# A change to a kernel

A Trainium2 kernel in raw Bass. Each change is traced through the code before it is run; then its result is given, and at the end why.

## The inputs

From the reference program:

~~~python
kernel_name = 'mk_decoder_preln_d2_seqx_r8_9c5384'
~~~

The reference program's inputs, by name, type and shape:

~~~text
x: float32 [16, 56, 256]
ctx_1024: float32 [16, 1500, 128]
L0_attn_Wq: float32 [256, 256]
L0_attn_bq: float32 [256]
L0_attn_Wk: float32 [256, 256]
L0_attn_bk: float32 [256]
L0_attn_Wv: float32 [256, 256]
L0_attn_bv: float32 [256]
L0_attn_Wo: float32 [256, 256]
L0_attn_bo: float32 [256]
L0_attn_alibi_slopes: float32 [16]
L0_xattn_Wq: float32 [256, 2048]
L0_xattn_Wk: float32 [128, 2048]
L0_xattn_Wv: float32 [128, 2048]
L0_xattn_Wo: float32 [2048, 256]
L0_xattn_gq: float32 [128]
L0_xattn_gk: float32 [128]
L0_ffn_factors: float32 [8, 256, 256]
L0_ffn_bias: float32 [256]
L1_attn_W_Q: float32 [256, 256]
L1_attn_W_K: float32 [128, 256]
L1_attn_W_V: float32 [128, 256]
L1_attn_W_O: float32 [256, 256]
L1_xattn_Wq: float32 [256, 256]
L1_xattn_bq: float32 [256]
L1_xattn_Wk: float32 [128, 256]
L1_xattn_bk: float32 [256]
L1_xattn_Wv: float32 [128, 256]
L1_xattn_bv: float32 [256]
L1_xattn_Wkv_dca: float32 [128, 512]
L1_xattn_bkv_dca: float32 [512]
L1_xattn_qn_w: float32 [16]
L1_xattn_qn_b: float32 [16]
L1_xattn_kn_w: float32 [16]
L1_xattn_kn_b: float32 [16]
L1_xattn_kn_dca_w: float32 [16]
L1_xattn_kn_dca_b: float32 [16]
L1_xattn_Wo: float32 [256, 256]
L1_xattn_bo: float32 [256]
L1_ffn_gate_w: float32 [16, 256]
L1_ffn_w1: float32 [16, 64, 256]
L1_ffn_w2: float32 [16, 256, 64]
L1_ffn_w3: float32 [16, 64, 256]
L1_ffn_ws_gate: float32 [256, 256]
L1_ffn_ws_up: float32 [256, 256]
L1_ffn_ws_down: float32 [256, 256]
L1_ffn_shared_gate_w: float32 [1, 256]
~~~

## The kernel

This version passes the check below. Parts that the changes do not touch are left out, as marked.

~~~python
from contextlib import ExitStack
import numpy as np
import concourse.bass as bass
from concourse import mybir
from concourse.alu_op_type import AluOpType as ALU
ACT = mybir.ActivationFunctionType
AX = mybir.AxisListType
F32 = mybir.dt.float32
F32R = mybir.dt.float32r
U32 = mybir.dt.uint32
P = 128
B, S, D = 16, 56, 256
R = 2 * S
NT = B // 2
G = 2
SL = 64
H, HD = 16, 16
HM = 8
KC = D // P
W = HM * S
C = 1500
CD = 128
CR = 125
CT = C // CR
NDCA = 16
# ... lines 26 to 29 left out
CHUNK = 3
# ... lines 31 to 36 left out
RING, GROUP = 16, 4
SPLIT, KEY = 3, 6
# ... lines 39 to 41 left out
LAST = SUMS_AT + 3
NARROW = range(3, 8)
Q_BANKS, K_BANKS = (1, 5), (2, 0)
# ... lines 45 to 51 stand in the diff
QW = 4 * S
class Step:
    def __init__(self, sem, n=1):
        self.sem, self.n = sem, n
    def credit(self, eng):
        eng.sem_inc(self.sem, CREDIT * self.n)
    def done(self, index):
# ... lines 59 to 64 stand in the diff
    return CR if layer == 0 else min(CR, C - NDCA - t * CR)
def at_first(b):
    return isinstance(b, int) and b == 0
# ... lines 68 to 72 left out
def batch_at(first, u, lag):
    at = tile_at(first, u, lag)
    return at[0] if at and at[1] == 0 else None
# ... lines 76 to 82 left out
class Buffers:
    def __init__(self, T, PT, va, Km, qT, Z, mx, rc, cx, cT):
        self.T, self.PT, self.va, self.Km, self.qT = T, PT, va, Km, qT
        self.Z, self.mx, self.rc, self.cx, self.cT = Z, mx, rc, cx, cT
def build(nc, a, out):
    ctx = ExitStack()
    with ctx:
# ... lines 90 to 94 left out
        def step(name, n=1):
            s = Step(sem(name), n)
            by_engine[name.split("_")[0]].append(s)
            return s
        PS = ctx.enter_context(nc.psum_tensor("PS", [P, 8, 512], F32))
        x = sb("x", [P, NT, D])
        ident = sb("ident", [P, P])
# ... lines 102 to 115 left out
        keyT = sb("keyT", [P, 3, KC, CR])
# ... lines 117 to 137 left out
        def region(start, size):
            used[start] = 0
            def take(*shape):
                n = int(np.prod(shape))
                at = start + used[start]
# ... lines 143 to 184 left out
        wo_x1 = take(KC, D)
# ... lines 186 to 202 left out
        DCA = Buffers(NDCA, pT_dca, dca_values, take(G, 2, KC, HM * NDCA), take(G, KC, S + SL),
# ... lines 204 to 233 left out
        cxT = take(C)
        cxn = take(CT, CD)
        take = region(M0 + 4 * H * S, KC * D)
        un = take(QW)
# ... lines 238 to 278 left out
        sp_vo, sp_xs = sem("sp_vo"), sem("sp_xs")
# ... lines 280 to 285 left out
        pool_init = sem("pool_init")
# ... lines 287 to 289 left out
        dve_x = step("dve_x")
# ... lines 291 to 304 left out
        pe_cT, act_cT = step("pe_cT"), step("act_cT")
# ... lines 306 to 310 left out
        sp_cxT = [step(f"sp_cxT{c}", 16) for c in range(CT // CHUNK)]
        sp_cxn = [step(f"sp_cxn{c}", 16) for c in range(CT // CHUNK)]
        act_whi, dve_wlo = sem("act_whi"), sem("dve_wlo")
        act_chi, dve_clo, act_qhi, dve_qlo = step("act_chi"), step("dve_clo"), step("act_qhi", 2), step("dve_qlo", 2)
# ... lines 315 to 327 left out
        act_q1, dve_q1m, dve_kmd = step("act_q1"), step("dve_q1m", 2), step("dve_kmd", 2)
        act_yh, pe_vd, dve_vd = sem("act_yh"), sem("pe_vd"), sem("dve_vd")
# ... lines 330 to 341 left out
        def loop(eng, start, end):
            return nc.Fori(start, end, 1, engines=bass.OrderedEngineSet([eng.engine]), hint_back_edge=True)
        block = ctx.enter_context(nc.Block())
        @block.sync
        def _(sp):
# ... lines 347 to 349 left out
            for dst, name in ((ident, "ident"), (wq0, "wq0"), (wk0, "wk0"), (wv0, "wv0"), (bqk0, "bqk0")):
# ... lines 351 to 359 left out
            def context(X):
                def part(b, c):
                    span = slice(c * CHUNK * CR, (c + 1) * CHUNK * CR)
                    sp.dma_start(cxT[:, span], a["ctxT"][b, :, span]).then_inc(sp_cxT[c].sem, 16)
                def part_rows(b, c):
                    span = slice(c * CHUNK * CR, (c + 1) * CHUNK * CR)
                    sp.dma_start(cxn[0:CR, c * CHUNK:(c + 1) * CHUNK, :],
                                 a["ctx"][b, span, :].rearrange("(t r) c -> r t c", r=CR)).then_inc(sp_cxn[c].sem, 16)
                def next_part(b, c):
                    wait(sp, act_chi, (X * B + b - 1) * (CT // CHUNK) + c)
                    wait(sp, dve_clo, (X * B + b - 1) * (CT // CHUNK) + c)
                    part(b, c)
                def next_rows(b, c):
                    wait(sp, pe_pv, (X * B + b - 1) * CT + CHUNK * c + CHUNK - 1)
                    part_rows(b, c)
                def parts(b, rows):
                    for c in range(CT // CHUNK):
# ... lines 377 to 385 stand in the diff
                parts(1, False)
                with loop(sp, 2, B - 1) as b:
                    parts(b, True)
                if X == 0:
                    for c in range(CT // CHUNK):
                        next_rows(B - 2, c)
                    for c in range(CT // CHUNK - 1):
                        next_rows(B - 1, c)
                    sp.wait_ge(sp_vo, 16)
                    for n in range(RING - CT):
                        last = (B - 1) * CT - (RING - CT) + n
                        if n == RING - CT - 1:
                            next_rows(B - 1, CT // CHUNK - 1)
                        wait(sp, pe_pv, last)
                        wait(sp, dve_sum, last)
                        at = slice(n * 2 * W, (n + 1) * 2 * W)
                        sp.dma_start(v_flat[:, at], vo_out[:, at]).then_inc(sp_vo, 16)
# ... lines 403 to 408 left out
            for dst, name in ((wq_x1, "wq_x1"), (wkv_d, "wkv_d"), (wo_x1, "wo_x1"), (ydT, "ydT"),
# ... lines 410 to 414 left out
                sp.dma_start(dst, a[name]).then_inc(sp_w1, 16)
            wait(sp, pe_y, NT + 2 * ROWS_AT[3] + 1)
            sp.dma_start(wop_a, a["wop_x1"][:, 0:3]).then_inc(sp_wop, 16)
# ... lines 418 to 423 stand in the diff
            sp.wait_ge(sp_xs, 16)
            wait(sp, pe_pv, (2 * B - 1) * CT - 1)
            sp.dma_start(x[0:R, :, :].rearrange("p j d -> p (j d)"), x_out).then_inc(sp_xs, 16)
# ... lines 427 to 429 left out
            for j in range(1, NT, G):
                wait(sp, dve_x, 6 * NT + j)
# ... lines 432 to 434 left out
        def _(pe):
            for s in by_engine["pe"]:
                s.credit(pe)
            def norm_T(js, L, bank=0):
                for g, j in enumerate(js):
                    wait(pe, dve_xn, L + j)
                    wait(pe, act_xT, L + j - 1)
                    for k in range(KC):
                        ins = pe.transpose(PS[:, bank, k * R:(k + 1) * R], xn[0:R, g, k * P:(k + 1) * P],
                                           ident[0:R, 0:R])
                    ins.then_inc(pe_xT.sem, 1)
            def project(left, right, row, bank, ready=None, first=0):
                y = PS[0:R, bank, first:first + D]
                if row is not None:
                    at = slice(32 * row, 32 * row + 1)
                    pe.matmul(y, ones[at, 0:R], rows[at, :], start=True, stop=False)
                if ready is not None:
                    wait(pe, *ready)
                for n, (le, ri) in enumerate(zip(left, right)):
                    ins = pe.matmul(y, le, ri, start=(row is None and n == 0), stop=(n == len(left) - 1))
                ins.then_inc(pe_y.sem, 1)
            def self_scores(js, U, J, ready):
                for g, j in enumerate(js):
                    for s, n in ready:
                        wait(pe, s, n + j)
                    wait(pe, act_cT, U + j - G)
                    wait(pe, dve_x, J + j - G)
# ... lines 462 to 477 left out
            def self_probabilities_T(js, U, ready):
                for g, j in enumerate(js):
                    wait(pe, *ready(j))
                    for n in range(2):
                        for p in range(4):
                            h = 2 * (4 * n + p)
                            ins = pe.transpose(PS[:, S_BANKS[g][n], p * P:(p + 1) * P],
                                               SA.Z[:, g, h:h + 2, :].rearrange("p h t -> p (h t)"), ident[:, :])
# ... lines 486 to 496 left out
            def context_out(js, U, V, wout, row):
# ... lines 498 to 502 left out
                for g, j in enumerate(js):
                    project([V.cT[:, g, k] for k in range(KC)], [wout[:, k, :] for k in range(KC)], row, S_BANKS[g][0],
                            ready=(act_cT, U + j))
            pe.wait_ge(sp_w0, 16 * 16)
            pe.wait_ge(pool_init, 7)
# ... lines 508 to 551 left out
            def context_part(X, b, t):
                if t % CHUNK == 0:
                    wait(pe, act_chi, (X * B + b) * (CT // CHUNK) + t // CHUNK)
                    wait(pe, dve_clo, (X * B + b) * (CT // CHUNK) + t // CHUNK)
            def tile_of(t, n_rows):
                return [c[:, t * CR:t * CR + n_rows] for c in (c_hi, c_lo)]
# ... lines 558 to 562 left out
            def keys(b, t, half):
                context_part(0, b, t)
                for n in (0, 1) if half == 0 else (2, 3):
# ... lines 566 to 573 left out
                    three_passes(PS[0:CR, key_bank(t, n), :], tile_of(t, CR), [w[:, n * 512:(n + 1) * 512] for w in (w_hi, w_lo)])\
                        .then_inc(pe_kp.sem, 1)
            def scores(b, t, k):
                K = b * CT + t
                wait(pe, dve_t, K - 1)
                for m in range(2):
                    if t == 0:
                        pe.wait_ge(dve_qlo.sem, dve_qlo.done(b) - 1 + m)
                    ins = three_passes(PS[0:CR, 2 + m, 0:W], tile_of(t, CR), (q_hi[:, m, :], q_lo[:, m, :]))
                ins.then_inc(pe_sx.sem, 1)
            def keys_1(b, t):
# ... lines 585 to 588 left out
                bank = t % 2
                three_passes(PS[0:n_rows, bank, :], tile_of(t, n_rows), (w_hi[:, 0:2 * D], w_lo[:, 0:2 * D]))
                pe.matmul(PS[0:n_rows, bank, 0:D], b_sel[:, 0:n_rows], b_rows, start=False, stop=True, skip_group_check=True)\
                    .then_inc(pe_k1.sem, 1)
            def keys_1T(b, t):
# ... lines 594 to 596 left out
                for m in range(KC):
                    ins = pe.transpose(PS[:, 5, m * CR:m * CR + n_rows],
                                       centred(t)[0:n_rows, m * P:(m + 1) * P], ident[0:n_rows, 0:n_rows])
                ins.then_inc(pe_k1T.sem, 1)
            def scores_1(b, t):
# ... lines 602 to 607 stand in the diff
                ins.then_inc(pe_sx.sem, 1)
            def weighted_values(b, t, k):
                K = (B + b) * CT + t
                p, odd = score_tile(1, k), k // CT % 2
# ... lines 612 to 617 stand in the diff
                    for j in range(4):
                        h = 4 * r + j
                        ins = pe.matmul(PS[32 * j:32 * j + HV, 4, r * S:(r + 1) * S], value_tile(odd, t)[0:n_rows, h, :],
# ... lines 621 to 623 left out
            def sums_to_heads(b):
# ... lines 625 to 627 left out
                pe.matmul(PS[:, 6, 0:QW], zsel[:, :], un, start=True, stop=True).then_inc(pe_zs.sem, 1)
            def weighted_context(b, t, k):
                if t % CHUNK == 0:
                    wait(pe, sp_cxn[t // CHUNK], b)
# ... lines 632 to 635 left out
                for m in range(2):
                    ins = pe.matmul(PS[:, 4 + m, 0:W], cxn[0:CR, t, :], p[0:CR, m * W:(m + 1) * W],
                                    start=(t == 0), stop=(t == CT - 1))
                ins.then_inc(pe_pv.sem, 1)
            def maxima_T(X, b):
# ... lines 641 to 646 left out
                for q in range(7):
                    ins = pe.transpose(PS[:, 6 + q // 4, (q % 4) * CR:(q % 4 + 1) * CR], Mx[0:CR, q * P:(q + 1) * P],
                                       ident[0:CR, 0:CR])
                ins.then_inc(pe_mT.sem, 1)
            def to_all_partitions(col, done):
                for m, chunks in enumerate((range(0, 4), range(4, 7))):
                    if col is mcol:
# ... lines 654 to 656 left out
                    for q in chunks:
                        ins = pe.matmul(PS[:, 6 + m, q % 4 * P:(q % 4 + 1) * P], col[:, q:q + 1].broadcast_to([P, P]), ident[:, :],
                                        start=True, stop=True, skip_group_check=True)
                    ins.then_inc(done[0].sem, 1)
            def sum_columns(b):
# ... lines 662 to 664 left out
                for q in range(7):
                    ins = pe.matmul(PS[:, 7, 4 * CR + q:4 * CR + q + 1], Zs[0:CR, q * P:(q + 1) * P], ones[0:CR, 0:1],
                                    start=True, stop=True, skip_group_check=True)
                ins.then_inc(pe_zc.sem, 1)
            def output_rows(j):
# ... lines 670 to 673 left out
                if s:
                    wait(pe, dve_x, NT + 2 * ROWS_AT[s - 1] + g)
                ot = OTe[j // 3] if j < 4 else OTs[:, g]
                project([ot[:, h, :] for h in range(H)], [vo[:, h, :] for h in range(H)], None, 2 + g)
            def cross_attention(X):
                def slot(first, u):
                    key, score, value = (tile_at(first, u, lag) for lag in (KEY, SCORE, PV))
                    turn, spread, summed, shared = (batch_at(first, u, lag) for lag in (TURN, TURN + 1, SUMS_AT, SUMS_AT + 1))
                    if key and X == 0:
                        keys(key[0], key[1], 0)
                    elif key:
                        keys_1(key[0], key[1])
                    if value:
                        (weighted_context, weighted_values)[X](*value)
                    if X == 1 and tile_at(first, u, KEY + 2):
                        keys_1T(*tile_at(first, u, KEY + 2)[:2])
                    if X == 1 and turn is not None:
                        maxima_T(1, turn)
                    if spread is not None:
                        to_all_partitions(mcol, (pe_mb, X * B + spread))
                    if X == 0 and summed is not None:
                        sum_columns(summed)
                    if X == 0 and shared is not None:
                        to_all_partitions(zcol, (pe_zb, shared))
                    if key and X == 0:
                        keys(key[0], key[1], 1)
                    if score and X == 0:
                        scores(*score)
                    elif score:
                        scores_1(*score[:2])
                    if X == 0 and turn is not None:
                        maxima_T(0, turn)
                    if X == 1 and shared is not None:
                        sums_to_heads(shared)
                    if X == 0 and isinstance(first, int) and first == B and u in EARLY:
                        if EARLY[u] == 0:
                            pe.wait_ge(sp_vo, 16 + 16 * (RING - CT))
# ... lines 711 to 719 stand in the diff
            wait(pe, dve_x, NT - 1)
            value_output(P, wvT_x0, wo_x0, 0)
            pe.wait_ge(dve_setup, 2)
# ... lines 723 to 731 left out
            def query_T(k4):
# ... lines 733 to 735 left out
                for h in range(4):
                    ins = pe.transpose(PS[:, 5 + n % 2, h * R:(h + 1) * R], qn_a[0:R, 4 * n + h, :], ident[0:R, 0:R])
# ... lines 738 to 746 left out
            def next_norm_T(j):
                wait(pe, dve_xn, NT + j)
                wait(pe, act_xT, NT + j - 1)
                for k in range(KC):
                    ins = pe.transpose(PS[:, 0, k * R:(k + 1) * R], xn[0:R, j % G, k * P:(k + 1) * P], ident[0:R, 0:R])
# ... lines 752 to 764 left out
            def mixed(s):
                for g, j in enumerate((G * s, G * s + 1)):
                    wait(pe, act_xT, 2 * NT + (2 if s == 3 else 0) + j)
                    if s:
                        wait(pe, dve_x, NT + 2 * MIX_AT[s - 1] + g)
                    project([xT_mix[:, g, k] for k in range(KC)], [fmix[:, k, :] for k in range(KC)], 1, (4, 7)[g])
            def dca_value_heads(n):
# ... lines 772 to 776 left out
                ins.then_inc(pe_vd, 1)
# ... lines 778 to 818 left out
            for n in range(2):
# ... lines 820 to 822 left out
                for m in range(KC):
                    ins = pe.transpose(PS[:, 1, m * P:(m + 1) * P], kd[:, n, m * P:(m + 1) * P], ident[:, :])
# ... lines 825 to 828 left out
            wait(pe, dve_x, NT + 2 * ROWS_AT[3] + 1)
            front_1((0, 1), True)
            norm_T((6, 7), 2 * NT + 2, bank=3)
            mixed(3)
            wait(pe, dve_x, 3 * NT - 1)
# ... lines 834 to 841 left out
            def dca_queries_T(js):
                for g, j in enumerate(js):
                    wait(pe, dve_q1n, j)
                    for k in range(KC):
                        ins = pe.transpose(PS[:, Q_BANKS[g], k * R:(k + 1) * R], qs[0:R, g, k * P:(k + 1) * P], ident[0:R, 0:R])
# ... lines 847 to 863 left out
            with loop(pe, 0, NT // G - 1) as i:
                tiles(i, True)
            tiles(NT // G - 1, False)
            def dca_scores(js):
                for g, j in enumerate(js):
                    wait(pe, act_q1, j)
                    wait(pe, dve_kmd, j)
                    wait(pe, dve_x, 4 * NT + (j if j < G else j - 2 * G) - G)
                    for b in range(2):
                        for m in range(KC):
                            at = m * HM * NDCA
                            ins = pe.matmul(PS[SL * b:SL * b + SL, S_BANKS[g][0], at:at + HM * NDCA],
                                            DCA.qT[:, g, m, S * b:S * b + SL], DCA.Km[:, g, b, m], start=True, stop=True,
                                            skip_group_check=True)
# ... lines 878 to 885 stand in the diff
                    wait(pe, act_cT, 2 * NT + j - G)
                    for m in range(KC):
                        ins = pe.transpose(PS[:, S_BANKS[g][1], m * P:(m + 1) * P], DCA.Z[:, g, m * P:(m + 1) * P], ident[:, :])
                    ins.then_inc(pe_pTd.sem, 1)
            def dca_weighted(js):
                for g, j in enumerate(js):
                    wait(pe, act_pTd, j)
                    for b in range(2):
                        for m in range(KC):
                            ins = pe.matmul(PS[SL * b:SL * b + SL, S_BANKS[g][0], m * HM * HV:(m + 1) * HM * HV],
                                            DCA.PT[:, g, m, SL * b:SL * b + SL], DCA.va[:, 2 * j + b, m, :],
                                            start=True, stop=True, skip_group_check=True)
                    ins.then_inc(pe_o.sem, 1)
            def dca_context_T(js):
                for g, j in enumerate(js):
                    wait(pe, dve_cx, 2 * NT + j)
                    for k in range(KC):
                        ins = pe.transpose(PS[:, S_BANKS[g][1], k * P:(k + 1) * P], DCA.cx[:, g, k * P:(k + 1) * P], ident[:, :])
                    ins.then_inc(pe_cT.sem, 1)
            for i in range(NT // G):
                js, after = pair(i), pair(i + 1)
                if after:
                    dca_queries(after)
# ... lines 909 to 912 left out
                if pair(i + 2):
                    if i > 0:
                        wait(pe, dve_x, 4 * NT + js[0] - 1)
                    norm_T(pair(i + 2), 4 * NT)
                dca_weighted(js)
                dca_context_T(js)
# ... lines 919 to 930 stand in the diff
                wait(pe, dve_ot, B + 2 * j + 1)
                wait(pe, dve_x, 5 * NT + j - 2)
                project([Qall[:, 2 * j, 0, r * R:(r + 1) * R] for r in range(4)], wop_x1, None, 2 + j % 2)
            pe.wait_ge(sp_moe, 3 * 16)
            wait(pe, dve_x, 6 * NT - 1)
            def expert_norm_T(j):
                wait(pe, dve_xn, 5 * NT + j)
                wait(pe, act_xT, 5 * NT + j - 1)
                wait(pe, dve_x, 6 * NT + j - 3)
                for k in range(KC):
                    ins = pe.transpose(PS[:, 0, k * R:(k + 1) * R], xn[0:R, j % G, k * P:(k + 1) * P], ident[0:R, 0:R])
# ... lines 942 to 957 left out
            def hidden_T(j):
                wait(pe, dve_h, j)
                for n in range(3):
                    if n == 0:
                        wait(pe, act_xT, 5 * NT + min(j + 2, NT - 1))
                        wait(pe, dve_x, 6 * NT + j - 1)
# ... lines 964 to 967 left out
                    for c in range(4 * n, min(4 * n + 4, FA // P)):
                        ins = pe.transpose(PS[:, 7 if n == 1 else 0, (c % 4) * R:(c % 4 + 1) * R],
                                           hm[0:R, j % G, c * P:(c + 1) * P], ident[0:R, 0:R])
                    ins.then_inc(pe_hT.sem, 1)
            def experts_out(j):
                wait(pe, act_hT, j)
                project([hT[:, j % G, c] for c in range(FA // P)], [w2[:, c, :] for c in range(FA // P)], None, 0)
# ... lines 975 to 986 left out
        def _(act):
            for s in by_engine["act"]:
                s.credit(act)
            def norm_T(js, L, to=xT, bank=0):
# ... lines 991 to 994 left out
            def self_values(js, U, pairs):
                for g, j in enumerate(js):
                    wait(act, pe_v, U + j)
                    for e in range(2):
                        at = slice(SL * e, SL * e + S)
# ... lines 1000 to 1016 left out
            def context_out(js, U, V, bias):
                for g, j in enumerate(js):
# ... lines 1019 to 1021 left out
                    if bias is not None:
                        act.activation(to[:, 0], c[:, 0], ACT.Identity, bias=bias[:, 0:1])
                        act.activation(to[:, 1], c[:, 1], ACT.Identity, bias=bias[:, 1:2]).then_inc(act_cT.sem, 1)
                    else:
                        act.copy(to, c).then_inc(act_cT.sem, 1)
            act.wait_ge(pool_init, 7)
# ... lines 1028 to 1033 left out
            def tiles(i, more):
                js = [i * G + g for g in range(G)]
                after = [j + G for j in js]
                self_values(js, 0, PAIRS)
                if more:
                    norm_T(after, 0)
# ... lines 1040 to 1042 left out
                if more:
                    queries_0(after)
# ... lines 1045 to 1048 left out
            with loop(act, 0, NT // G - 1) as i:
# ... lines 1050 to 1056 left out
            def squares(b, t, half):
                K = b * CT + t
                for n in (0, 1) if half == 0 else (2, 3):
                    wait(act, pe_kp, K * 4 + n)
                    if n in SUMMED[t]:
                        i = sum(SUMS[:t]) + SUMMED[t].index(n)
                        wait(act, dve_ss, b * sum(SUMS) + i - 2)
                        act.activation(sqr[0:CR, i % 2, :], PS[0:CR, key_bank(t, n), :], ACT.Square).then_inc(act_sq.sem, 1)
                    else:
                        wait(act, pool_vek, K - 2)
                        done = b * sum(ACC) + sum(ACC[:t]) + 4 * (n // 2)
                        for h in range(4):
                            wait(act, act_scrap, done + h - 2)
                            act.activation(scrap[h % 2][0:CR, :], PS[0:CR, key_bank(t, n), h * XD:(h + 1) * XD], ACT.Square,
                                           accum_out=ssr[0:CR, t % 2, 4 * n + h:4 * n + h + 1]).then_inc(act_scrap.sem, 1)
            def key_squares_1(b, t, odd):
                n_rows = rows_in(1, t)
                bank = t % 2
                wait(act, pe_k1, b * CT + t)
                wait(act, dve_k1ss, b * CT + t - 1)
                act.activation(squared[0:n_rows, :, 0:HD], PS[0:n_rows, bank, 0:D].rearrange("p (h d) -> p h d", h=H),
                               ACT.Square, scale=HD ** -0.5).then_inc(act_k1s.sem, 1)
                wait(act, pe_k1T, b * CT + t - 3)
                act.copy(centred(t)[0:n_rows, :], PS[0:n_rows, bank, 0:D]).then_inc(act_k1c.sem, 1)
                wait(act, pe_pv, (B + b - 2) * CT + t)
                act.copy(value_tile(odd, t)[0:n_rows, :, 1:HV],
                         PS[0:n_rows, bank, D:2 * D].rearrange("p (h d) -> p h d", h=H)).then_inc(act_v.sem, 1)
            def keys_T(b, t):
                n_rows = rows_in(1, t)
                wait(act, pe_k1T, b * CT + t)
                wait(act, pe_sx, B * CT + b * CT + t - 3)
                act.activation(keyT[:, t % 3, :, 0:n_rows], PS[:, 5, 0:KC * CR].rearrange("p (m r) -> p m r", m=KC)[:, :, 0:n_rows],
                               ACT.Identity, scale=lncol[:, 2:3], bias=lncol[:, 3:4]).then_inc(act_k1T.sem, 1)
# ... lines 1090 to 1095 stand in the diff
                   .then_inc(act_t.sem, 1)
            def split_context(X, b, c):
                span = slice(c * CHUNK * CR, (c + 1) * CHUNK * CR)
                wait(act, sp_cxT[c], X * B + b)
                last = (b - 1) * CT + CHUNK * c + CHUNK - 1
                if X == 0 and not at_first(b):
                    wait(act, pe_sx, last)
                elif X == 1 and not at_first(b):
                    wait(act, pe_k1, last)
                act.copy(c_hi[:, span], cxT[:, span]).then_inc(act_chi.sem, 1)
            def split_queries(b):
                if not at_first(b):
# ... lines 1108 to 1118 left out
            def keep_maxima(X, b):
                u = X * B + b
                if X == 0 and not at_first(b):
                    wait(act, pool_d, u * CT - 1)
                if X == 1 or not at_first(b):
                    wait(act, dve_d, u * CT - 1)
                for m, n in enumerate((512, 2 * W - 512)):
                    act.wait_ge(pe_mb.sem, pe_mb.done(u) - 1 + m)
                    act.copy(Mb[0:CR, m * 512:m * 512 + n], PS[0:CR, 6 + m, 0:n]).then_inc(act_mb.sem, 1)
# ... lines 1128 to 1131 left out
            def keep_outputs(X, b):
# ... lines 1133 to 1136 left out
                else:
                    wait(act, dve_ot, B + b - 1)
                    act.copy(un, PS[:, 4, 0:QW]).then_inc(act_un.sem, 1)
            def stage_early(j):
                if j == 0:
                    wait(act, dve_ss, B * sum(SUMS) - 1)
                    wait(act, dve_clo, B * (CT // CHUNK) - 1)
# ... lines 1144 to 1151 left out
            def cross_attention(X):
                def slot(first, u):
                    key, less, value = (tile_at(first, u, lag) for lag in (KEY, EXP, PV))
                    spread, shared, queries = (batch_at(first, u, lag) for lag in (TURN + 1, SUMS_AT + 1, SCORE))
                    if X == 0 and queries is not None:
                        split_queries(queries)
                    if key and X == 0:
                        squares(key[0], key[1], 0)
                    elif key:
                        key_squares_1(key[0], key[1], key[2] // CT % 2)
                    if spread is not None:
                        keep_maxima(X, spread)
                    if less and X == 0 and less[1] == 0:
                        probabilities(X, *less)
                    if key and X == 0:
                        squares(key[0], key[1], 1)
# ... lines 1168 to 1175 stand in the diff
                        probabilities(X, *less)
                    if X == 1 and tile_at(first, u, SCORE):
                        keep_scores(*tile_at(first, u, SCORE))
                    if value and value[1] == CT - 1:
                        keep_outputs(X, value[0])
                    if X == 0 and isinstance(first, int) and first == B and u + 2 in EARLY:
                        stage_early(EARLY[u + 2])
                for u in range(GROUP * CT):
                    slot(0, u)
                with loop(act, 1, B // GROUP) as i:
                    for u in range(GROUP * CT):
                        slot(i * GROUP, u)
                for u in range(LAST):
                    slot(B, u)
# ... lines 1190 to 1248 left out
            norm_T((6, 7), 2 * NT + 2, to=xT_mix, bank=3)
            act.wait_ge(pool_init, 13)
# ... lines 1251 to 1254 left out
            def dca_queries_T(js):
                for g, j in enumerate(js):
                    wait(act, pe_q1T, j)
                    wait(act, dve_q1m, j - G)
                    act.activation(DCA.qT[:, g, :, 0:R], PS[:, Q_BANKS[g], 0:KC * R].rearrange("p (m r) -> p m r", m=KC),
# ... lines 1260 to 1276 left out
            with loop(act, 0, NT // G - 1) as i:
                tiles(i, True)
            tiles(NT // G - 1, False)
            for i in range(NT // G):
# ... lines 1281 to 1286 stand in the diff
                for g, j in enumerate(js):
                    wait(act, pe_pTd, j)
                    act.copy(DCA.PT[:, g], PS[:, S_BANKS[g][1], 0:KC * P].rearrange("p (m q) -> p m q", m=KC))\
                       .then_inc(act_pTd.sem, 1)
                if pair(i + 2):
                    norm_T(pair(i + 2), 4 * NT)
# ... lines 1293 to 1300 stand in the diff
                act.copy(xT[:, j % G], PS[:, 0, 0:KC * R].rearrange("p (k r) -> p k r", k=KC)).then_inc(act_xT.sem, 1)
            def hidden_T(j):
                for n in range(3):
                    act.wait_ge(pe_hT.sem, pe_hT.done(j) - 2 + n)
# ... lines 1305 to 1322 left out
        def _(dve):
            for s in by_engine["dve"]:
                s.credit(dve)
            def norm_stats(js, L, J):
                for g, j in enumerate(js):
                    if J > 0:
                        wait(dve, dve_x, J - NT + j)
# ... lines 1330 to 1345 left out
            def less_largest(js, U, V, banks, largest, z):
                for g, j in enumerate(js):
                    s = banks(g).rearrange("p m (h t) -> p m h t", h=HM)
# ... lines 1349 to 1371 left out
            def add_rows(js, J, banks=(2, 2), first=(0, 0)):
                for g, j in enumerate(js):
                    wait(dve, pe_y, J + j)
                    dve.tensor_tensor(x[0:R, j, :], x[0:R, j, :], PS[0:R, banks[g], first[g]:first[g] + D], ALU.add)\
                       .then_inc(dve_x.sem, 1)
            dve.wait_ge(sp_w0, 16 * 16)
            dve.wait_ge(sp_x, 16)
            dve.wait_ge(pool_init, 7)
# ... lines 1380 to 1392 left out
            def tiles(i, more):
                js = [i * G + g for g in range(G)]
                after = [j + G for j in js]
# ... lines 1396 to 1427 left out
            def scores(b, t, k):
# ... lines 1429 to 1434 left out
                dve.tensor_tensor(score_tile(0, k)[0:CR].rearrange("p (m h s) -> p m h s", m=2, h=HM),
                                  PS[0:CR, 2:4, 0:W].rearrange("p m (h s) -> p m h s", h=HM),
                                  by_head(rkr[0:CR, t % 6, :]), ALU.mult).then_inc(dve_t.sem, 1)
            def running_maximum(X, b, t, k):
# ... lines 1439 to 1445 left out
                if t == 0:
                    wait(dve, pe_mT, X * B + b - 1)
                    dve.tensor_copy(Mx[0:CR, :], s).then_inc(dve_mxr.sem, 1)
# ... lines 1449 to 1451 left out
            def sum_probabilities(b, t, k):
# ... lines 1453 to 1455 left out
                if t == 0:
                    wait(dve, pe_zc, b - 1)
                    dve.tensor_copy(Zs[0:CR, :], p).then_inc(dve_sum.sem, 1)
                else:
                    wait(dve, dve_sum, K - 1)
                    dve.tensor_tensor(Zs[0:CR, :], Zs[0:CR, :], p, ALU.add).then_inc(dve_sum.sem, 1)
# ... lines 1462 to 1470 left out
            def reciprocal_sums(u):
                wait(dve, pe_zc, u)
                dve.reciprocal(zcol[:, 0:7], PS[:, 7, 4 * CR:4 * CR + 7]).then_inc(dve_zcol.sem, 1)
            def outputs_1(b, odd):
                wait(dve, pe_zs, b)
                dve.reciprocal(rzb, PS[:, 6, 0:QW]).then_inc(dve_zr.sem, 1)
# ... lines 1477 to 1479 left out
                dve.tensor_tensor(o, un.rearrange("p (r s) -> p r s", r=4), rzb.rearrange("p (r s) -> p r s", r=4), ALU.mult)\
# ... lines 1481 to 1486 left out
            def split_context(X, b, c):
                span = slice(c * CHUNK * CR, (c + 1) * CHUNK * CR)
                wait(dve, act_chi, (X * B + b) * (CT // CHUNK) + c)
                dve.tensor_tensor(c_lo[:, span], cxT[:, span], c_hi[:, span].bitcast(F32), ALU.subtract)\
                   .then_inc(dve_clo.sem, 1)
# ... lines 1492 to 1515 left out
            def row_added(j):
                s = j // G
                wait(dve, pe_y, NT + 2 * (ROWS_AT[s] - s) + j)
                dve.tensor_tensor(x[0:R, j, :], x[0:R, j, :], PS[0:R, 2 + j % G, 0:D], ALU.add).then_inc(dve_x.sem, 1)
            def cross_attention(X):
                def slot(first, u):
                    key, score, less, value = (tile_at(first, u, lag) for lag in (KEY, SCORE, LESS, PV))
                    turn, summed, done, queries = (batch_at(first, u, lag) for lag in (TURN, SUMS_AT, SUMS_AT + 2, SCORE))
                    if X == 0 and queries is not None:
                        split_queries(queries)
                    if key and X == 0:
                        key_norms(key[0], key[1])
                    if X == 1 and tile_at(first, u, KEY + 2):
                        normal_keys(*tile_at(first, u, KEY + 2)[:2])
                    if key and X == 1:
                        key_sums(key[0], key[1])
                    if X == 1 and turn is not None:
                        maxima(B + turn)
# ... lines 1534 to 1541 stand in the diff
                        sum_probabilities(*value)
                    if X == 0 and score:
                        scores(*score)
                    if X == 0 and turn is not None:
                        maxima(turn)
                    if X == 0 and score:
                        running_maximum(X, *score)
                    if X == 1:
                        ahead = tile_at(first, u, SCORE + 1)
                        if ahead and ahead[1] < CT - 1:
                            running_maximum(X, *ahead)
                        if score and score[1] == CT - 1:
                            running_maximum(X, *score)
                    if X == 0 and isinstance(first, int) and first == B and u - 2 in EARLY:
                        row_added(EARLY[u - 2])
                    if done is not None and X == 0:
                        outputs(X, done)
                    elif done is not None:
                        outputs_1(done, (u - SUMS_AT - 2) // CT % 2)
                for u in range(GROUP * CT):
                    slot(0, u)
                with loop(dve, 1, B // GROUP) as i:
                    for u in range(GROUP * CT):
                        slot(i * GROUP, u)
                for u in range(LAST):
                    slot(B, u)
# ... lines 1568 to 1617 left out
            def centre(v, n, at):
                v = v.rearrange("p (n d) -> p n d", d=HD)
                dve.wait_ge(dve_setup, at)
                dve.tensor_reduce(mean[:, 0:n], v, AX.X, ALU.add).then_inc(dve_setup, 1)
                dve.wait_ge(dve_setup, at + 1)
                dve.tensor_scalar(mean[:, 0:n], mean[:, 0:n], 1.0 / HD, None, ALU.mult).then_inc(dve_setup, 1)
                dve.wait_ge(dve_setup, at + 2)
                dve.tensor_tensor(v, v, mean[:, 0:n].unsqueeze(2).broadcast_to([P, n, HD]), ALU.subtract)\
                   .then_inc(dve_setup, 1)
            def dca_value_heads(n):
                dve.wait_ge(pe_vd, n + 1)
# ... lines 1629 to 1678 left out
            dve.wait_ge(pool_init, 13)
# ... lines 1680 to 1712 left out
            def dca_masked_keys(js):
                for g, j in enumerate(js):
                    for b in range(2):
                        dve.tensor_tensor(DCA.Km[:, g, b].rearrange("p m (h t) -> p m h t", h=HM),
# ... lines 1717 to 1720 left out
            def tiles(i, more):
                js = [i * G + g for g in range(G)]
                after = [j + G for j in js]
                if more:
                    wait(dve, dve_x, 3 * NT - 1)
                    norm(after, 3 * NT, 0)
# ... lines 1727 to 1729 left out
                if more:
                    rotate(after)
# ... lines 1732 to 1743 left out
                add_rows(js, 3 * NT, banks=(3, 6))
            with loop(dve, 0, NT // G - 1) as i:
                tiles(i, True)
            tiles(NT // G - 1, False)
            def dca_less_largest(g, j):
                s = PS[:, S_BANKS[g][0], 0:H * NDCA].rearrange("p (m h t) -> p m h t", m=KC, h=HM)
                wait(dve, pe_s, 2 * NT + j)
                top_of = DCA.mx[:, g, :].rearrange("p (m h) -> p m h", m=KC)
                dve.tensor_reduce(top_of, s, AX.X, ALU.max).then_inc(dve_mx.sem, 1)
                wait(dve, dve_mx, NT + j)
                dve.tensor_tensor(DCA.Z[:, g, :].rearrange("p (m h t) -> p m h t", m=KC, h=HM), s,
                                  top_of.unsqueeze(3).broadcast_to([P, KC, HM, NDCA]), ALU.subtract).then_inc(dve_z.sem, 1)
            def dca_masked_queries(g, j):
                wait(dve, act_q1, j)
                for m in range(KC):
                    dve.tensor_tensor(Qall[:, 2 * j:2 * j + 2, m].rearrange("p b (h s) -> p b h s", h=HM),
                                      DCA.qT[:, g, m, 0:R].rearrange("p (b s) -> p b s", b=2).unsqueeze(2)
                                      .broadcast_to([P, 2, HM, S]),
# ... lines 1762 to 1768 stand in the diff
                    norm_stats(next_but_one, 4 * NT, 4 * NT)
                if after:
                    dca_query_bias(after)
                if next_but_one:
                    norm_rows(next_but_one, 4 * NT)
                for g, j in enumerate(js):
                    if after:
                        dca_query_sum(g, after[g])
                    dca_less_largest(g, j)
                dca_masked_queries(0, js[0])
                if i > 0:
                    dca_add_rows(pair(i - 1))
                dca_masked_queries(1, js[1])
# ... lines 1782 to 1787 stand in the diff
            dca_add_rows(js)
            dve.wait_ge(pool_init, 14)
            cross_attention(1)
            dve.wait_ge(sp_xs, 32)
            with loop(dve, 0, NT // G) as i:
                add_rows([i * G + g for g in range(G)], 5 * NT, banks=(2, 3))
            def expert_norm(j):
                g = j % G
                wait(dve, dve_x, 5 * NT + j)
# ... lines 1797 to 1849 left out
            def expert_added(j):
                wait(dve, pe_y, 6 * NT + j)
                dve.tensor_tensor(x[0:R, j, :], x[0:R, j, :], PS[0:R, 0, 0:D], ALU.add).then_inc(dve_x.sem, 1)
# ... lines 1853 to 1863 left out
        def _(pool):
            for s in by_engine["pool"]:
                s.credit(pool)
            pool.memset(nhalf[:, :], -0.5).then_inc(pool_init, 1)
            pool.memset(ones[:, :], 1.0).then_inc(pool_init, 1)
            def clear_self(count):
                pool.memset(SA.qT, 0.0).then_inc(pool_init, 1)
                pool.memset(SA.va, 0.0).then_inc(pool_init, 1)
                pool.memset(SA.Z[:, :, :, S:SL], 0.0).then_inc(pool_init, 1)
                pool.wait_ge(pool_init, count)
                pool.memset(SA.va[0:SL, :, :, :, HD:HV], 1.0).then_inc(pool_init, 1)
                pool.wait_ge(pool_init, count + 1)
                pool.memset(SA.va[SL:P, :, :, :, HV + HD:2 * HV], 1.0).then_inc(pool_init, 1)
                pool.wait_ge(pool_init, count + 2)
# ... lines 1878 to 1900 left out
            def less_maximum(b, t, k):
# ... lines 1902 to 1907 left out
                pool.tensor_tensor(s, s, Mb[0:CR, DIFF[0]:], ALU.subtract).then_inc(pool_d.sem, 1)
# ... lines 1909 to 1915 left out
            def cross_attention(X):
                def slot(first, u):
                    key, less = tile_at(first, u, KEY), tile_at(first, u, LESS)
                    if X == 1 and key:
                        key_norms_1(key[0], key[1])
                    if X == 0 and less and not (isinstance(less[0], int) and less[0] == B - 1):
                        less_maximum(*less)
                    if X == 0 and key:
                        key_norms(key[0], key[1])
# ... lines 1925 to 1946 left out
            def queries(i, more):
                js = [i * G + g for g in range(G)]
                for u in range(4 * G):
# ... lines 1950 to 1952 left out
                    heads = slice(4 * n, 4 * n + 4)
# ... lines 1954 to 1960 left out
            with loop(pool, 0, NT // G - 1) as i:
# ... lines 1962 to 1982 left out
            pool.memset(DCA.qT, 0.0).then_inc(pool_init, 1)
            norm((6, 7), 2 * NT + 2, 1e-5)
            with loop(pool, 1, NT // G) as i:
# ... lines 1986 to 1992 left out
            for i in range(NT // G):
                if pair(i + 1):
                    norm(pair(i + 1), 4 * NT, 1e-5)
# ... lines 1996 to 2005 stand in the diff
            cross_attention(1)
            with loop(pool, 0, NT // G) as i:
                norm([i * G + g for g in range(G)], 5 * NT, 1e-5)
def layout(v):
# ... lines 2010 to 2014 left out
    out = {
# ... lines 2016 to 2026 left out
        "ctx": f["ctx_1024"], "ctxT": f["ctx_1024"].transpose(0, 2, 1),
# ... lines 2028 to 2032 left out
    out.update(
# ... lines 2034 to 2040 left out
        wo_x1=chunks(f["L1_xattn_Wo"]),
# ... lines 2042 to 2066 left out
    out.update(
        ident=np.eye(P, dtype=np.float32),
# ... lines 2069 to 2088 left out
~~~

## The check

Each version is built for the chip and then run in the instruction-level simulator with its race detector on. The run must end, and the outputs must be finite and agree with the reference within bounds. A version can fail by a data race, a semaphore race, a deadlock, NaN or inf, wrong values, a read of memory that it has not written, or a refusal by the build. The simulator fills memory that was never written with NaN and refuses most reads of bytes that still belong to an earlier tile.

## Change 1, to the kernel above

~~~diff
--- before.py
+++ after.py
@@ -45,7 +45,7 @@
 S_BANKS = ((3, 4), (6, 7))
 PAIRS = H // 2
 ROWS_AT, MIX_AT = (0, 1, 3, 5), (2, 4, 6, 7)
-DCA_ROWS = ((2, 0), (0, D))
+DCA_ROWS, DCA_LAST_ROWS = ((2, 0), (0, D)), ((2, 0), (5, 0))
 EARLY = {14: 0, 18: 1, 21: 2}
 DIFF = (4 * S, W * 2)
 HV = HD + 1
@@ -59,6 +59,8 @@
         return (index + 1 + CREDIT) * self.n
 def wait(eng, step, index):
     eng.wait_ge(step.sem, step.done(index))
+def dca_rows_at(g, j):
+    return (DCA_ROWS if j < NT - G else DCA_LAST_ROWS)[g]
 def pair(i):
     return range(i * G, (i + 1) * G) if i < NT // G else None
 def rows_in(layer, t):
@@ -377,9 +379,9 @@
                         next_part(b + 1, c)
                         if rows and X == 0:
                             next_rows(b - 1, c)
-                for c in range(CT // CHUNK):
-                    part(0, c)
                 if X == 0:
+                    for c in range(CT // CHUNK):
+                        part(0, c)
                     for c in range(CT // CHUNK):
                         part_rows(0, c)
                 parts(0, False)
@@ -418,6 +420,12 @@
             sp.wait_ge(act_whi, 4)
             sp.wait_ge(dve_wlo, 2)
             sp.dma_start(wop_x1[3], a["wop_x1"][:, 3]).then_inc(sp_wop, 16)
+            sp.wait_ge(pe_vd, 8)
+            for c in range(CT // CHUNK):
+                wait(sp, act_chi, (B - 1) * (CT // CHUNK) + c)
+                wait(sp, dve_clo, (B - 1) * (CT // CHUNK) + c)
+                span = slice(c * CHUNK * CR, (c + 1) * CHUNK * CR)
+                sp.dma_start(cxT[:, span], a["ctxT"][0, :, span]).then_inc(sp_cxT[c].sem, 16)
             wait(sp, dve_x, 5 * NT - 1)
             sp.dma_start(x_out, x[0:R, :, :].rearrange("p j d -> p (j d)")).then_inc(sp_xs, 16)
             context(1)
@@ -602,6 +610,9 @@
                 n_rows = rows_in(1, t)
                 wait(pe, act_k1T, b * CT + t)
                 wait(pe, act_t, b * CT + t - 1)
+                if at_first(b) and t == 0:
+                    wait(pe, dve_q1m, NT - 1)
+                    wait(pe, dve_x, 5 * NT - 1)
                 for m in range(2):
                     ins = pe.matmul(PS[0:n_rows, 2 + m, 0:W], keyT[:, t % 3, m, 0:n_rows], Qall[:, b, m, :],
                                     start=True, stop=True)
@@ -612,6 +623,9 @@
                 n_rows = rows_in(1, t)
                 if t == 0:
                     wait(pe, act_un, B + b - 1)
+                if at_first(b) and t == 0:
+                    pe.wait_ge(pool_init, 19)
+                    pe.matmul(PS[:, 4, 0:QW], ident[:, :], un, start=True, stop=True)
                 wait(pe, act_v, b * CT + t)
                 wait(pe, act_p, K)
                 for r in range(4):
@@ -711,9 +725,13 @@
                         output_rows(EARLY[u])
                 for u in range(GROUP * CT):
                     slot(0, u)
-                with loop(pe, 1, B // GROUP) as i:
-                    for u in range(GROUP * CT):
-                        slot(i * GROUP, u)
+                if X == 0:
+                    with loop(pe, 1, B // GROUP) as i:
+                        for u in range(GROUP * CT):
+                            slot(i * GROUP, u)
+                else:
+                    for u in range(GROUP * CT, B * CT):
+                        slot(0, u)
                 for u in range(LAST):
                     slot(B, u)
             pe.wait_ge(sp_wx0, 8 * 16)
@@ -878,8 +896,9 @@
                     ins.then_inc(pe_s.sem, 1)
             def dca_rows(js):
                 for g, j in enumerate(js):
-                    project([DCA.cT[:, g, k] for k in range(KC)], [wo_x1[:, k, :] for k in range(KC)], 2, DCA_ROWS[g][0],
-                            ready=(act_cT, 2 * NT + j), first=DCA_ROWS[g][1])
+                    bank, first = dca_rows_at(g, j)
+                    project([DCA.cT[:, g, k] for k in range(KC)], [wo_x1[:, k, :] for k in range(KC)], 2, bank,
+                            ready=(act_cT, 2 * NT + j), first=first)
             def dca_probabilities_T(js):
                 for g, j in enumerate(js):
                     wait(pe, act_e, 2 * NT + j)
@@ -919,12 +938,8 @@
                 if after:
                     dca_queries_T(after)
             dca_rows(js)
-            wait(pe, dve_q1m, NT - 1)
             pe.wait_ge(dve_wlo, 3)
             pe.wait_ge(act_whi, 6)
-            wait(pe, dve_x, 5 * NT - 1)
-            pe.wait_ge(pool_init, 19)
-            pe.matmul(PS[:, 4, 0:QW], ident[:, :], un, start=True, stop=True)
             cross_attention(1)
             pe.wait_ge(sp_wop, 2 * 16)
             for j in range(NT):
@@ -1090,6 +1105,8 @@
             def keep_scores(b, t, k):
                 n_rows = rows_in(1, t)
                 K = B * CT + b * CT + t
+                if at_first(b) and t == 0:
+                    act.wait_ge(sp_xs, 16)
                 wait(act, pe_sx, K)
                 wait(act, pe_pv, K - RING)
                 act.copy(score_tile(1, k)[0:n_rows].rearrange("p (m w) -> p m w", m=2), PS[0:n_rows, 2:4, 0:W])\
@@ -1168,8 +1185,9 @@
                     if X == 0 and shared is not None:
                         keep_sums(shared)
                     for c in range(CT // CHUNK):
-                        if batch_at(first, u, SPLIT * c) is not None:
-                            split_context(X, batch_at(first, u, SPLIT * c), c)
+                        split = batch_at(first, u, SPLIT * c)
+                        if split is not None and not (X == 1 and c == 0 and at_first(split)):
+                            split_context(X, split, c)
                     if X == 1 and tile_at(first, u, KEY + 2):
                         keys_T(*tile_at(first, u, KEY + 2)[:2])
                     if less and (X == 1 or less[1]):
@@ -1281,6 +1299,8 @@
                 js, after = pair(i), pair(i + 1)
                 if after:
                     dca_query_squares(after)
+                else:
+                    split_context(1, 0, 0)
                 for g, j in enumerate(js):
                     wait(act, dve_z, 2 * NT + j)
                     act.activation(DCA.Z[:, g, :], DCA.Z[:, g, :], ACT.Exp, scale=HD ** -0.5).then_inc(act_e.sem, 1)
@@ -1293,8 +1313,6 @@
                 context_out(js, 2 * NT, DCA, bvcol)
                 if after:
                     dca_queries_T(after)
-            wait(act, dve_x, 5 * NT - 1)
-            act.wait_ge(sp_xs, 16)
             cross_attention(1)
             def expert_norm_T(j):
                 wait(act, pe_xT, 5 * NT + j)
@@ -1534,8 +1552,9 @@
                     if X == 0 and summed is not None:
                         reciprocal_sums(summed)
                     for c in range(CT // CHUNK):
-                        if batch_at(first, u, SPLIT * c + 1) is not None:
-                            split_context(X, batch_at(first, u, SPLIT * c + 1), c)
+                        split = batch_at(first, u, SPLIT * c + 1)
+                        if split is not None and not (X == 1 and c == 0 and at_first(split)):
+                            split_context(X, split, c)
                     if less:
                         less_maximum(X, *less)
                     if X == 0 and value:
@@ -1762,7 +1781,8 @@
                                       hmask[:, :].unsqueeze(1).unsqueeze(3).broadcast_to([P, 2, HM, S]), ALU.mult)\
                        .then_inc(dve_q1m.sem, 1)
             def dca_add_rows(js):
-                add_rows(js, 4 * NT, banks=[bank for bank, _ in DCA_ROWS], first=[first for _, first in DCA_ROWS])
+                at = [dca_rows_at(g, j) for g, j in enumerate(js)]
+                add_rows(js, 4 * NT, banks=[bank for bank, _ in at], first=[first for _, first in at])
             for i in range(NT // G):
                 js, after, next_but_one = pair(i), pair(i + 1), pair(i + 2)
                 if next_but_one:
@@ -1782,6 +1802,8 @@
                 if after:
                     dca_masked_keys(after)
                     dca_normal_query(0, after[0])
+                if not after:
+                    split_context(1, 0, 0)
                 normal_context(js, 2 * NT, DCA)
                 if after:
                     dca_normal_query(1, after[1])
@@ -1996,10 +2018,10 @@
                 for g, j in enumerate(pair(i)):
                     wait(pool, dve_q1ss, j)
                     rsqrt_rows(rs1a[0:R, g, :], ss1a[0:R, g, :], R, H, pool_q1v, pool_q1r, j)
-            wait(pool, dve_x, 5 * NT - 1)
             pool.memset(squared[:, :, HD:HV], 1e-6).then_inc(pool_init, 1)
             pool.memset(un, 0.0).then_inc(pool_init, 1)
             pool.memset(v_even[:, :, :, 0:1], 1.0).then_inc(pool_init, 1)
+            wait(pool, dve_x, 5 * NT - 1)
             pool.memset(v_last[:, :, :, 0:1], 1.0).then_inc(pool_init, 1)
             for part in values_at:
                 pool.memset(part[:, :, :, 0:1], 1.0).then_inc(pool_init, 1)
~~~

### Trace

1. The diff in order:
- `DCA_LAST_ROWS` and `dca_rows_at` put the second row of the last pair in PSUM bank 5, column 0.
- In `context(1)` SP no longer issues `part(0, c)`. Four new SP DMAs into `cxT` sit before the wait on `dve_x`, behind `pe_vd`, `act_chi` and `dve_clo`.
- `scores_1` gets waits on `dve_q1m` and `dve_x`. `weighted_values` gets `pool_init` 19 and the zero matmul into bank 4.
- PE unrolls X == 1 over `range(48, 192)`.
- `dca_rows` and `dca_add_rows` take banks from the helper.
- PE loses four lines before `cross_attention(1)`. Act loses `dve_x` and `sp_xs`, the latter moving into `keep_scores`.
- Act and DVE call `split_context(1, 0, 0)` in the last DCA trip and skip it later.
- Pool sets `squared`, `un` and `v_even` before its `dve_x` wait.

2. Bank choice. `NT - G` is 6, so j = 0..5 keep banks 2 and 0 (columns 256..511), j = 6 takes bank 2 and j = 7 takes bank 5. PE and DVE call the same helper with the same j. `add_rows` indexes both lists by g. Row width 256 fits a 2 KiB bank.

3. Who else holds bank 5 at that point? `Q_BANKS[1]` is 5, last written by `dca_queries_T(pair(3))` in trip i = 2. Act copies it to `DCA.qT` in its own trip 2. The last `dca_rows` waits `act_cT` at 2*NT + 7, which Act increments in trip 3, after that copy on its FIFO queue. Bank 5 is free.

4. Does `keys_1T` overwrite bank 5 before DVE adds row 7? It transposes `centred(t)`, which DVE processes in `normal_keys`. DVE reaches that only after `dca_add_rows(js)` and `pool_init` 14. The waits at lines 594 to 596 are left out; the old kernel already needed PE to follow DVE's result there, and such a wait covers the add as well.

5. Bank 0 under `keys_1(0, 0)`. Row 5 of pair 2 sat in bank 0. In trip 3 DVE runs `dca_add_rows(pair(2))` and only later `split_context(1, 0, 0)`, which raises `dve_clo`. `context_part` on PE waits for `dve_clo` at 64, and VectorE is FIFO, so the read of bank 0 has ended. Row 7 no longer lives there. Bank 1 (`t = 1`) was `Q_BANKS[0]`, drained by Act in trip 2, before the `act_cT` that PE has waited for.

6. Banks 2, 3 and 4. Row 6 is in bank 2 when PE enters cross attention. The first writer of 2 and 3 is `scores_1(0, 0)`, which now waits `dve_x` 5*NT - 1 = 39, so both adds are finished. It also waits `dve_q1m` at 7 before reading `Qall`. Bank 4 held DCA transposes that Act consumed before `act_cT`.

7. The zero matmul. It is in `weighted_values` at b = 0, t = 0, before the r loop writes 17 of each 32 partitions. `pool_init` goes 14 `squared`, 15 `un`, 16 `v_even`, 17 `v_last`, then the parts up to 19; the order of increments is unchanged, so 19 still covers `un` and all ones columns. Act writes `un` only in `keep_outputs`, after values of batch 0. Its operands are as before.

8. `cxT` DMAs. Chunk c waits `act_chi` and `dve_clo` at 60 + c, the final X = 0 splits, so both readers of the old chunk have ended. Increments to `sp_cxT[c]` stay one batch at a time: number 16 is this load, and `next_part(1, c)` comes only after splits 64 + c. No two loads share one semaphore in flight. The former protection from `dve_x` against other tenants of those bytes is replaced by `pe_vd` 8. The region and the number of `pe_vd` increments stand in left-out lines.

9. Split order. Act writes `act_chi` 64 at trip 3, then chunks 1, 2, 3 at u = 3, 6, 9. The skip removes only X == 1, c == 0 with integer batch 0, and register batches make `at_first` false. DVE does the same with lag 1. Thus 64 increments for X = 1 remain in the old sequence. `c_hi` chunk 0 was last read by PE in X = 0, long finished.

10. Deadlock? Act in trip 3 waits `sp_cxT[0]`; SP needs `pe_vd` 8, which belongs to DCA set-up before trip 0. DVE waits for `act_chi` 64, issued at the top of Act's trip 3. Act's next wait is `dve_z` of pair 3, and DVE produces that in `dca_less_largest` before its split. PE's first keys need both splits and neither split needs those keys. `scores_1` waits `dve_x` 39, DVE's own add before cross attention. `keep_scores` waits `sp_xs` 16; SP stores x after `dve_x` 39, before `context(1)`. No cycle is visible.

11. Act without its two waits. What does it write before they are met again? Chunks of `c_hi`, `squared`, `centred`, the first `value_tile`s and `keyT`. Score tiles are guarded by `sp_xs` 16 in `keep_scores`. Pool formerly waited only `dve_x`, not `sp_xs`, before memsetting the value tiles, so the value storage was not ordered after the x store and should not lie in `x`. `v_last` and the parts remain behind `dve_x`. Act reaches t = 11 at u = 17, and the three-slot `keyT` ring waits on `pe_sx` of t - 3, hence on `scores_1(0, 0)` and `dve_x` 39, well before that.

12. Pool's early memsets. `dve_q1ss` at 7 comes in trip 2, so `un`, `squared` and `v_even` are written while PE may still read `wo_x1` and DCA buffers. `un` lies in `region(M0 + 4 * H * S, KC * D)`. A tenant live in DCA would be raced. The addresses of `wo_x1`, `v_even` and `squared` are left out; the printed lines show no overlap.

13. PE unroll. First trip u = 48 equals old i = 1, u = 0: batch 4 less lag. Last is u = 191. A ring of 16 divides 48, and 48 // 12 = 4 is even, so `score_tile` and `odd` match Act and DVE, which still loop. `at_first` holds only for batch 0, so the added waits and the zero matmul occur once. `slot(B, u)` is unchanged.

14. Weighing. The PSUM moves, semaphore counts and wait cycle hold. The riskiest new accesses are Pool's early memsets and the early `cxT` DMA, whose tenants are unseen; for PSUM it is `keys_1(0, 0)` in bank 0, closed by `wait(pe, dve_clo, ...)` after DVE's add. If it fails, the likeliest way would be a race on aliased SBUF. The forecast is a pass.

Verdict before the run: it passes the check (chance of passing: 69 in 100).

### Result

The version passed the check. It also gave the right result on a Trainium2 chip.

## Why change 1 passed

A near version failed with a data race:

~~~text
PsumBankConflict: PSUM bank conflict (core 0): PE WRITE(PS) and the earlier Activation READ(PS) both use PSUM bank 7, partitions 0-31, and nothing orders them: the earlier instruction is Activation instruction #2393 and engine PE is only synchronized with Activation instructions through #2391.
Prior Instruction I-17659 : ACT Activation out=[dt.float32@big_set+32720:[[33244, 128], [1, 112]]] in=[dt.float32@PS_set+3712:[[4096, 128], [64, 2], [1, 56]], dt.float32@bvcol_set+1:[[4, 128], [1, 1]], 1, 0] func=ActivationFunctionType.Identity  update:S[act_cT]++1
[cut]
~~~

From that version to this one:

~~~diff
--- before.py
+++ after.py
@@ -46,5 +46,5 @@
 PAIRS = H // 2
 ROWS_AT, MIX_AT = (0, 1, 3, 5), (2, 4, 6, 7)
-DCA_ROWS, DCA_LAST_ROWS = ((2, 0), (0, D)), ((2, 0), (7, 0))
+DCA_ROWS, DCA_LAST_ROWS = ((2, 0), (0, D)), ((2, 0), (5, 0))
 EARLY = {14: 0, 18: 1, 21: 2}
 DIFF = (4 * S, W * 2)
~~~

The easiest place to break was the new PSUM home of the last row. In `project` the row matmul (`pe.matmul(y, ones[at, 0:R], rows[at, :], start=True, stop=False)`) stands before `wait(pe, *ready)`. For j = 7, therefore, `act_cT` of row 7 does not protect PE's first write. PE then has only `act_cT` of row 6, waited for in the g = 0 projection.

The near version put that row in bank 7, which is `S_BANKS[1][1]`. Act's `context_out` reads row 7's transposed context there. The message fits: offset 3712 = 7*512 + 128 is the second half `c[:, 1]`, with `bvcol` column 1, updating `act_cT`. That is #2393, while PE is synchronised only through #2391, likely row 6's second half two instructions earlier.

`DCA_LAST_ROWS = ((2, 0), (5, 0))` avoids this. Bank 5's last reader is Act's `dca_queries_T` copy for pair 3 in trip 2. Act is strict FIFO, so row 6's `act_cT` in trip 3 already covers it.

The deciding rule comes from the message and the PSUM skill page: two engines on one bank and quadrant must be ordered. The code supplies the early write. On the reader's side, `dca_add_rows` takes the same bank.

The trace in hindsight. The outcome was right, but bank 5 was closed by the wrong line. Step 3 is false: "The last `dca_rows` waits `act_cT` at 2*NT + 7" as the protection. That wait (index 23) follows the row matmul, the first write to bank 5. What holds is index 22, row 6's wait, or `act_pTd` in `dca_weighted`. Step 3's reasoning would have passed bank 7 too.

Steps 4, 7, 8, 11 and 12 rest partly on left-out lines: `keys_1T`'s waits, the number of value parts, the `pe_vd` count, and the SBUF addresses. The result settles those doubts for the simulator; the stated chip run gave the right result.

To carry over. When a PSUM output moves to another bank, find the first matmul that writes it, including a bias matmul placed before the ready wait, and check that waits already passed cover the bank's last reader on the other engine.
